# A change to a kernel

A Trainium2 kernel in Tile. Each change is traced through the code before it is run; then its result is given, and at the end why.

## The kernel

This version passes the check below. Parts that the changes do not touch are left out, as marked.

~~~python
import math
from contextlib import ExitStack
import concourse.bass as bass
import concourse.tile as tile
from concourse import mybir
from concourse.masks import make_identity
from concourse._compat import with_exitstack
F32 = mybir.dt.float32
F32R = mybir.dt.float32r
AF = mybir.ActivationFunctionType
ALU = mybir.AluOpType
AX = mybir.AxisListType
PSUM = bass.MemoryType.PSUM
DRAM = bass.MemoryType.DRAM
P = 128
EPS = 1e-5
MASKED_BIAS = -10000.0
MASK_FILL = -1e8
@with_exitstack
def decoder_layer(
    ctx: ExitStack,
    tc: tile.TileContext,
# ... lines 23 to 29 left out
    wq_t: bass.AP,
    bq: bass.AP,
    wk_t: bass.AP,
    bk: bass.AP,
# ... lines 34 to 46 left out
):
    nc = tc.nc
    T, L, E = x.shape
    KV = ctx_t.shape[2]
    M, INNER = w1.shape
    H = 16
    D = E // H
    NC = E // P
    HC = P // D
    NB = L // P
    NT = 4
    N = NT * P
    NU = L // N
    NJ = INNER // 2
# ... lines 61 to 68 stand in the diff
    def all_partitions(src, n, name, pool, dtype=F32):
        t = pool.tile([P, n], dtype, name=name)
        nc.gpsimd.dma_start(out=t, in_=src.partition_broadcast(P))
        return t
    def per_feature(src, name, pool):
        t = pool.tile([P, NC], F32, name=name)
        with nc.allow_non_contiguous_dma(reason="a bias, once"):
            nc.gpsimd.dma_start(out=t, in_=src.rearrange("(c p) -> p c", p=P))
        return t
    def column(src):
        return src.rearrange("(m o) -> m o", o=1)
    def split3(ps, lh, ll, rh, rl, n):
        for c in range(n):
            nc.tensor.matmul(ps, lh(c), rh(c), start=(c == 0), stop=False)
            nc.tensor.matmul(ps, lh(c), rl(c), start=False, stop=False)
            nc.tensor.matmul(ps, ll(c), rh(c), start=False, stop=(c == n - 1))
    ident = const.tile([P, P], F32, name="ident")
    make_identity(nc, ident)
    neg_half = const.tile([P, NT], F32, name="neg_half")
    nc.gpsimd.memset(neg_half, -0.5)
    x1 = [dram.tile([T, P, E], F32, name=f"x1_{b}") for b in range(NB)]
    wq_d = [dram.tile([P, NC, E], F32, name=f"wq_d{i}") for i in range(2)]
    wo_d = [dram.tile([P, NC, E], F32, name=f"wo_d{i}") for i in range(2)]
    win_d = [dram.tile([P, NC, 2 * M], F32, name=f"win_d{i}") for i in range(2)]
    wout_d = [dram.tile([P, E], F32, name=f"wout_d{i}") for i in range(2)]
    kt_d = [dram.tile([E, T * KV], F32, name=f"kt_d{i}") for i in range(2)]
    kx_d = dram.tile([4, T * KV], F32, name="kx_d")
    v_d = dram.tile([KV, T, E], F32, name="v_d")
    bias_d = [dram.tile([P, E], F32, name=f"bias_d{i}") for i in range(2)]
    def layernorm(xt, pool):
        stats = pool.tile([P, NT, 6], F32, name="stats")
        mv = pool.tile([P, NT, 2], F32, name="mv")
# ... lines 101 to 107 stand in the diff
        nc.vector.scalar_tensor_tensor(shift, mv[:, :, 0], -1.0, rstd, ALU.mult, ALU.mult)
        return rstd, shift
# ... lines 110 to 120 stand in the diff
        nc.vector.tensor_tensor(dl, ps, dh, ALU.subtract)
# ... lines 122 to 132 stand in the diff
            if scale == 1.0:
                nc.scalar.copy(dh, st)
                nc.gpsimd.tensor_tensor(dl, st, dh, ALU.subtract)
            else:
                nc.scalar.mul(dh, st, scale)
                nc.vector.scalar_tensor_tensor(dl, st, scale, dh, ALU.mult, ALU.subtract)
# ... lines 139 to 148 stand in the diff
        wol = wts.tile([P, NC, E], F32R, name="wol")
        for i in range(3):
            for c in range(NC):
                cols = slice(i * E, (i + 1) * E)
                split_weight(
                    qkv_wt[c * P : (c + 1) * P, cols], wh[:, c, cols], wl[:, c, cols], SCALE if i == 0 else 1.0
                )
        bqk = all_partitions(qkv_b[0 : 2 * E], 2 * E, "bqk", wts)
        nc.vector.tensor_scalar(bqk[:, 0:E], bqk[:, 0:E], SCALE, None, ALU.mult)
        def folded(bias_v, bias_o, w, name, pool, keep=None):
            bcol = per_feature(bias_v, name + "c", two)
            bc = one.tile([P, NC, P], F32, name="bc")
            nc.vector.tensor_copy(bc, bcol.unsqueeze(2).to_broadcast([P, NC, P]))
            ps = ps_mm.tile([P, E], F32, name="mm")
            for c in range(NC):
                nc.tensor.matmul(ps, bc[:, c, :], w(c), start=(c == 0), stop=(c == NC - 1))
            b = pool.tile([P, E], F32, name=name)
            nc.gpsimd.dma_start(out=b, in_=bias_o.partition_broadcast(P))
            nc.vector.tensor_tensor(b, ps, b, ALU.add)
            return b
        def split_square(src, dst):
            raw = one.tile([P, NC, E], F32, name="raw")
            nc.sync.dma_start(out=raw, in_=src.rearrange("(c p) f -> p c f", p=P))
            for c in range(NC):
                dst(c, raw[:, c, :])
            return lambda c: raw[:, c, :]
        def to_out(c, st):
            nc.scalar.copy(woh[:, c, :], st)
# ... lines 177 to 229 stand in the diff
            nc.vector.tensor_tensor(sc, sc, mx.unsqueeze(2).to_broadcast([P, T, T, H]), ALU.subtract)
            nc.scalar.activation(sc, sc, AF.Exp)
# ... lines 232 to 281 stand in the diff
                    h = stage.tile([P, E], F32R, name="sth")
                    lo = stage.tile([P, E], F32R, name="stl")
                    split_weight(wq_t[c * P : (c + 1) * P, :], h, lo, SCALE)
                    move(nc.sync, out=wq_d[0][:, c, :], in_=h)
                    move(nc.sync, out=wq_d[1][:, c, :], in_=lo)
            elif step == 1:
                def to_dram(c, st):
                    h = stage.tile([P, E], F32R, name="sth")
                    lo = stage.tile([P, E], F32R, name="stl")
                    nc.scalar.copy(h, st)
                    nc.gpsimd.tensor_tensor(lo, st, h, ALU.subtract)
                    move(nc.sync, out=wo_d[0][:, c, :], in_=h)
                    move(nc.sync, out=wo_d[1][:, c, :], in_=lo)
                w = split_square(wo_t, to_dram)
                b = folded(bv, bo, w, "b2_cross", two)
                nc.sync.dma_start(out=bias_d[0], in_=b)
            elif step == 2:
                st = stage.tile([P, NC, 2 * M], F32, name="st512")
                for i in range(2):
                    nc.sync.dma_start(
                        out=st[:, :, i * M : (i + 1) * M], in_=win.rearrange("(c p) m -> p c m", p=P)
# ... lines 303 to 305 left out
                nc.scalar.copy(h, st)
                nc.gpsimd.tensor_tensor(lo, st, h, ALU.subtract)
                move(nc.sync, out=win_d[0], in_=h)
                move(nc.sync, out=win_d[1], in_=lo)
                st = stage.tile([P, E], F32, name="st512")
                for i in range(2):
                    nc.sync.dma_start(out=st[i * M : (i + 1) * M, :], in_=wout)
                h = stage.tile([P, E], F32R, name="sth")
                lo = stage.tile([P, E], F32R, name="stl")
                nc.scalar.copy(h, st)
                nc.gpsimd.tensor_tensor(lo, st, h, ALU.subtract)
                move(nc.sync, out=wout_d[0], in_=h)
                move(nc.sync, out=wout_d[1], in_=lo)
                bcol = two.tile([P, 1], F32, name="b2c")
                nc.gpsimd.dma_start(out=bcol[0:M], in_=column(b2))
                bc = one.tile([P, NC, P], F32, name="bc")
                nc.vector.tensor_copy(bc[0:M, 0, :], bcol[0:M].to_broadcast([M, P]))
                ps = ps_mm.tile([P, E], F32, name="mm")
                nc.tensor.matmul(ps, bc[0:M, 0, :], st[0:M, :], start=True, stop=True)
                b = two.tile([P, E], F32, name="b2_cross")
                nc.gpsimd.dma_start(out=b, in_=bout.partition_broadcast(P))
                nc.vector.tensor_tensor(b, ps, b, ALU.add)
                nc.sync.dma_start(out=bias_d[1], in_=b)
            elif step == 3:
                ct = one.tile([P, NC, T * KV], F32, name="raw")
                nc.sync.dma_start(out=ct, in_=ctx_t.rearrange("(c p) t k -> p c (t k)", p=P))
                mask8 = all_partitions(mask, T * KV, "mask8", one, mybir.dt.uint8)
                valid = one.tile([P, T * KV], F32, name="valid")
                nc.vector.tensor_copy(valid, mask8)
                bk_sb = per_feature(bk, "bk_sb", one)
                fill = stage.tile([P, T * KV], F32, name="st512")
                nc.vector.tensor_scalar(fill, valid, -1.0, -MASK_FILL, ALU.add, ALU.mult)
                h = stage.tile([P, T * KV], F32R, name="sth")
                lo = stage.tile([P, T * KV], F32R, name="stl")
                nc.vector.tensor_copy(h, fill)
                nc.vector.tensor_tensor(lo, fill, h, ALU.subtract)
                move(nc.sync, out=kx_d[0:1, :], in_=h[0:1, :])
                move(nc.sync, out=kx_d[1:2, :], in_=lo[0:1, :])
                ones = stage.tile([P, T * KV], F32R, name="sth")
                nc.vector.tensor_scalar(ones, valid, 0.0, 1.0, ALU.mult, ALU.add)
                move(nc.sync, out=kx_d[2:4, :], in_=ones[0:2, :])
                for f in range(NC):
                    wk = stage.tile([P, NC, P], F32, name="st512")
                    nc.sync.dma_start(
                        out=wk, in_=wk_t[:, f * P : (f + 1) * P].rearrange("(c p) f -> p c f", p=P)
                    )
                    ps = ps_mm.tile([P, T * KV], F32, name="mm")
                    for c in range(NC):
                        nc.tensor.matmul(ps, wk[:, c, :], ct[:, c, :], start=(c == 0), stop=(c == NC - 1))
                    kf = stage.tile([P, T * KV], F32, name="st512")
                    nc.vector.scalar_tensor_tensor(kf, ps, bk_sb[:, f : f + 1], valid, ALU.add, ALU.mult)
                    h = stage.tile([P, T * KV], F32R, name="sth")
                    lo = stage.tile([P, T * KV], F32R, name="stl")
                    nc.vector.tensor_copy(h, kf)
                    nc.gpsimd.tensor_tensor(lo, kf, h, ALU.subtract)
                    move(nc.sync, out=kt_d[0][f * P : (f + 1) * P, :], in_=h)
                    move(nc.sync, out=kt_d[1][f * P : (f + 1) * P, :], in_=lo)
                for f in range(NC):
                    wv = stage.tile([P, NC, P], F32, name="st512")
                    nc.sync.dma_start(
                        out=wv, in_=wv_t[:, f * P : (f + 1) * P].rearrange("(c p) f -> p c f", p=P)
                    )
                    ps = ps_mm.tile([P, T, P], F32, name="mm")
                    for t in range(T):
                        for c in range(NC):
                            nc.tensor.matmul(
                                ps[:, t, :],
                                ct[:, c, t * KV : (t + 1) * KV],
                                wv[:, c, :],
                                start=(c == 0),
                                stop=(c == NC - 1),
                            )
# ... lines 378 to 393 stand in the diff
    def fetched(src, shape, name, dtype=F32R):
# ... lines 395 to 407 stand in the diff
    w1_sb = wts.tile([P, NJ], F32, name="w1_sb")
    b1_sb = wts.tile([P, NJ], F32, name="b1_sb")
    w2_sb = wts.tile([P, NJ], F32, name="w2_sb")
    with nc.allow_non_contiguous_dma(reason="small weights, once"):
        for i in range(2):
            rows = slice(i * M, (i + 1) * M)
            js = slice(i * NJ, (i + 1) * NJ)
            nc.gpsimd.dma_start(out=bin2[rows, :], in_=column(bin_))
# ... lines 416 to 619 stand in the diff
    from concourse.bass_utils import run_bass_kernel_spmd
    def as_is(name):
# ... lines 622 to 627 stand in the diff
        "mask": as_is("mask_BxS2_bf1").view(np.uint8).reshape(-1),
        "qkv_wt": flipped("L0_attn_qkv_w"),
# ... lines 630 to 639 stand in the diff
        "bo": as_is("L0_xattn_bo"),
        "win": as_is("L0_ffn_Win"),
        "bin_": as_is("L0_ffn_bin_"),
        "w1": as_is("L0_ffn_W1"),
        "b1": as_is("L0_ffn_b1"),
        "w2": as_is("L0_ffn_W2"),
        "b2": as_is("L0_ffn_b2"),
        "wout": as_is("L0_ffn_Wout"),
        "bout": as_is("L0_ffn_bout"),
    }
    nc = bacc.Bacc("TRN2", target_bir_lowering=False, num_devices=1)
    arrays, args = {}, []
    for name, a in given.items():
        arrays[f"in_{name}"] = a
        args.append(
            nc.dram_tensor(f"in_{name}", a.shape, mybir.dt.from_np(a.dtype), kind="ExternalInput").ap()
# ... lines 656 to 662 stand in the diff
~~~

## The check

Each version is built for the chip and then run in the instruction-level simulator with its race detector on. The run must end, and the outputs must be finite and agree with the reference within bounds. A version can fail by a data race, a semaphore race, a deadlock, NaN or inf, wrong values, a read of memory that it has not written, or a refusal by the build. The simulator fills memory that was never written with NaN and refuses most reads of bytes that still belong to an earlier tile. Tile gives a tile its slot at its first write; tiles of one tag take their slots in the order in which the code first writes them, while other ready work may be reordered; a deadlock over slots is found when the kernel is built.

## Change 1, to the kernel above

~~~diff
--- before.py
+++ after.py
@@ -61,8 +61,6 @@
     SCALE = 1.0 / math.sqrt(D)
     const = ctx.enter_context(tc.tile_pool(name="const", bufs=1))
     dram = ctx.enter_context(tc.tile_pool(name="dram", bufs=1, space=DRAM))
-    ps_mm = ctx.enter_context(tc.tile_pool(name="ps_mm", bufs=3, space=PSUM))
-    ps_tr = ctx.enter_context(tc.tile_pool(name="ps_tr", bufs=1, space=PSUM))
     def move(eng, out, in_):
         out, in_ = (a.bitcast(F32) if a.dtype == F32R else a for a in (out, in_))
         eng.dma_start(out=out, in_=in_)
@@ -101,7 +99,7 @@
         rstd = pool.tile([P, NT], F32, name="rstd")
         shift = pool.tile([P, NT], F32, name="shift")
         for i in range(NT):
-            nc.vector.bn_stats(stats[:, i, :], xt[:, i, :])
+            nc.vector.bn_stats(stats[:, i, :], xt[i])
             nc.vector.bn_aggr(mv[:, i, :], stats[:, i, :])
         nc.vector.tensor_scalar(rstd, mv[:, :, 1], EPS, None, ALU.add)
         nc.gpsimd.tensor_tensor(rstd, rstd, neg_half, ALU.pow)
@@ -110,11 +108,11 @@
     def normalised(xt, i, rstd, shift, pool):
         xn = pool.tile([P, E], F32, name="xn")
         nc.scalar.activation(
-            xn, xt[:, i, :], AF.Identity, bias=shift[:, i : i + 1], scale=rstd[:, i : i + 1]
+            xn, xt, AF.Identity, bias=shift[:, i : i + 1], scale=rstd[:, i : i + 1]
         )
         return xn
-    def transposed(dh, dl, src):
-        ps = ps_tr.tile([P, NC, P], F32, name="tr")
+    def transposed(dh, dl, src, pool, name):
+        ps = pool.tile([P, NC, P], F32, name=name)
         for c in range(NC):
             nc.tensor.transpose(ps[:, c, :], src[:, c * P : (c + 1) * P], ident)
         nc.scalar.copy(dh, ps)
@@ -122,11 +120,14 @@
     with ExitStack() as actx:
         wts = actx.enter_context(tc.tile_pool(name="wts", bufs=1))
         stage = actx.enter_context(tc.tile_pool(name="stage", bufs=2))
-        xp = actx.enter_context(tc.tile_pool(name="xp", bufs=2))
+        xp = actx.enter_context(tc.tile_pool(name="xp", bufs=10))
         one = actx.enter_context(tc.tile_pool(name="one", bufs=1))
         two = actx.enter_context(tc.tile_pool(name="two", bufs=2))
         three = actx.enter_context(tc.tile_pool(name="three", bufs=3))
-        ps_a = actx.enter_context(tc.tile_pool(name="ps_a", bufs=4, space=PSUM))
+        ps_mm = actx.enter_context(tc.tile_pool(name="ps_mm", bufs=1, space=PSUM))
+        ps_tr = actx.enter_context(tc.tile_pool(name="ps_tr", bufs=1, space=PSUM))
+        ps_a = actx.enter_context(tc.tile_pool(name="ps_a", bufs=3, space=PSUM))
+        ps_o = actx.enter_context(tc.tile_pool(name="ps_o", bufs=2, space=PSUM))
         def split_weight(src, dh, dl, scale=1.0, use=None, rows=P, n=E):
             st = stage.tile([P, n], F32, name=f"st{n}")
             nc.sync.dma_start(out=st[:rows], in_=src)
@@ -139,10 +140,13 @@
             if use is not None:
                 use(st)
         def load(b):
-            xt = xp.tile([P, T, E], F32, name="xt")
-            nc.sync.dma_start(out=xt, in_=x[:, b * P : (b + 1) * P, :].rearrange("t p e -> p t e"))
-            return xt
-        first = load(0)
+            state[b] = dict(x=[])
+            for t in range(T):
+                xt = xp.tile([P, E], F32, name="xt")
+                nc.sync.dma_start(out=xt, in_=x[t, b * P : (b + 1) * P, :])
+                state[b]["x"].append(xt)
+        state = {}
+        load(0)
         wh = wts.tile([P, NC, 3 * E], F32R, name="wh")
         wl = wts.tile([P, NC, 3 * E], F32R, name="wl")
         woh = wts.tile([P, NC, E], F32R, name="woh")
@@ -177,53 +181,63 @@
             nc.gpsimd.tensor_tensor(wol[:, c, :], st, woh[:, c, :], ALU.subtract)
         w = split_square(out_wt, to_out)
         b1_self = folded(qkv_b[2 * E : 3 * E], out_b, w, "b1_self", wts)
-        def self_attention(b, xt):
-            rstd, shift = layernorm(xt, two)
-            k = two.tile([P, T, E], F32, name="k")
-            v = two.tile([P, 6, E], F32, name="v")
-            vs = [v[:, 0, :], v[:, 1, :], v[:, 3, :], v[:, 4, :]]
-            sc = two.tile([P, T, T, H], F32, name="sc")
-            for t in range(T - 1):
-                nc.gpsimd.memset(sc[:, t, t + 1 :, :], MASKED_BIAS)
-            for t in range(T):
-                xn = normalised(xt, t, rstd, shift, two)
-                nc.gpsimd.tensor_tensor(xt[:, t, :], xt[:, t, :], b1_self, ALU.add)
-                xh = three.tile([P, NC, P], F32R, name="xh")
-                xl = three.tile([P, NC, P], F32R, name="xl")
-                transposed(xh, xl, xn)
-                q = two.tile([P, E], F32, name="q")
-                for i, dst in enumerate((q, k[:, t, :], vs[t])):
-                    ps = ps_a.tile([P, E], F32, name="mma")
-                    cols = slice(i * E, (i + 1) * E)
-                    split3(
-                        ps,
-                        lambda c: xh[:, c, :],
-                        lambda c: xl[:, c, :],
-                        lambda c: wh[:, c, cols],
-                        lambda c: wl[:, c, cols],
-                        NC,
-                    )
-                    if i == 2:
-                        nc.scalar.copy(dst, ps)
-                    else:
-                        nc.vector.tensor_tensor(dst, ps, bqk[:, cols], ALU.add)
-                for s0 in range(0, t + 1, 2):
-                    n = min(2, t + 1 - s0)
-                    prod = two.tile([P, 2, E], F32, name="prod")
-                    nc.vector.tensor_tensor(
-                        prod[:, :n, :],
-                        k[:, s0 : s0 + n, :],
-                        q.unsqueeze(1).to_broadcast([P, n, E]),
-                        ALU.mult,
-                    )
-                    nc.vector.tensor_reduce(
-                        sc[:, t, s0 : s0 + n, :],
-                        prod[:, :n, :].rearrange("p s (h d) -> p s h d", d=D),
-                        AX.X,
-                        ALU.add,
-                    )
-            nc.gpsimd.tensor_tensor(v[:, 2, :], v[:, 3, :], v[:, 4, :], ALU.add)
-            nc.gpsimd.tensor_tensor(v[:, 5, :], v[:, 1, :], v[:, 2, :], ALU.add)
+        def statistics(b):
+            state[b]["ln"] = layernorm(state[b]["x"], two)
+        def front(b, t):
+            s = state[b]
+            rstd, shift = s["ln"]
+            xn = normalised(s["x"][t], t, rstd, shift, two)
+            nc.gpsimd.tensor_tensor(s["x"][t], s["x"][t], b1_self, ALU.add)
+            xh = three.tile([P, NC, P], F32R, name="xh")
+            xl = three.tile([P, NC, P], F32R, name="xl")
+            transposed(xh, xl, xn, ps_tr, "trx")
+            s[t] = (xh, xl)
+        def scores(b, t):
+            s = state[b]
+            if t == 0:
+                s["k"] = two.tile([P, T, E], F32, name="k")
+                s["v"] = two.tile([P, 6, E], F32, name="v")
+                s["sc"] = two.tile([P, T, T, H], F32, name="sc")
+                for i in range(T - 1):
+                    nc.gpsimd.memset(s["sc"][:, i, i + 1 :, :], MASKED_BIAS)
+            k, v, sc = s["k"], s["v"], s["sc"]
+            xh, xl = s[t]
+            q = two.tile([P, E], F32, name="q")
+            for i, dst in enumerate((q, k[:, t, :], v[:, (0, 1, 3, 4)[t], :])):
+                ps = ps_a.tile([P, E], F32, name="mma")
+                cols = slice(i * E, (i + 1) * E)
+                split3(
+                    ps,
+                    lambda c: xh[:, c, :],
+                    lambda c: xl[:, c, :],
+                    lambda c: wh[:, c, cols],
+                    lambda c: wl[:, c, cols],
+                    NC,
+                )
+                if i == 2:
+                    nc.scalar.copy(dst, ps)
+                else:
+                    nc.vector.tensor_tensor(dst, ps, bqk[:, cols], ALU.add)
+            for s0 in range(0, t + 1, 2):
+                n = min(2, t + 1 - s0)
+                prod = two.tile([P, 2, E], F32, name="prod")
+                nc.vector.tensor_tensor(
+                    prod[:, :n, :],
+                    k[:, s0 : s0 + n, :],
+                    q.unsqueeze(1).to_broadcast([P, n, E]),
+                    ALU.mult,
+                )
+                nc.vector.tensor_reduce(
+                    sc[:, t, s0 : s0 + n, :],
+                    prod[:, :n, :].rearrange("p s (h d) -> p s h d", d=D),
+                    AX.X,
+                    ALU.add,
+                )
+            if t == T - 1:
+                nc.gpsimd.tensor_tensor(v[:, 2, :], v[:, 3, :], v[:, 4, :], ALU.add)
+                nc.gpsimd.tensor_tensor(v[:, 5, :], v[:, 1, :], v[:, 2, :], ALU.add)
+        def softmax(b):
+            sc = state[b]["sc"]
             mx = two.tile([P, T, H], F32, name="mx")
             sm = two.tile([P, T, H], F32, name="sm")
             nc.vector.tensor_reduce(mx, sc.rearrange("p t s h -> p t h s"), AX.X, ALU.max)
@@ -232,50 +246,49 @@
             nc.vector.tensor_reduce(sm, sc.rearrange("p t s h -> p t h s"), AX.X, ALU.add)
             nc.vector.reciprocal(sm, sm)
             nc.vector.tensor_tensor(sc, sc, sm.unsqueeze(2).to_broadcast([P, T, T, H]), ALU.mult)
-            for t in range(T):
-                at = two.tile([P, E], F32, name="at")
-                def weighted(eng, dst, s, slot, n=1):
-                    eng.tensor_tensor(
-                        dst.rearrange("p s (h d) -> p (s h) d", d=D),
-                        v[:, slot : slot + n, :].rearrange("p s (h d) -> p (s h) d", d=D),
-                        sc[:, t, s : s + n]
-                        .rearrange("p s h -> p (s h)")
-                        .unsqueeze(2)
-                        .to_broadcast([P, n * H, D]),
-                        ALU.mult,
-                    )
-                if t < 2:
-                    pr = two.tile([P, 2, E], F32, name="prg")
-                    eng = nc.gpsimd
-                    weighted(eng, pr[:, 0:1, :], 0, 0)
-                    weighted(eng, pr[:, 1:2, :], 1, 5 if t == 0 else 1)
-                    eng.tensor_tensor(at, pr[:, 0, :], pr[:, 1, :], ALU.add)
-                    if t == 1:
-                        pr = two.tile([P, 2, E], F32, name="prg")
-                        weighted(eng, pr[:, 0:1, :], 2, 2)
-                        eng.tensor_tensor(at, at, pr[:, 0, :], ALU.add)
-                else:
-                    eng = nc.vector
-                    pr = two.tile([P, 2, E], F32, name="prod")
-                    pr2 = two.tile([P, 2, E], F32, name="prod")
-                    weighted(eng, pr, 0, 0, 2)
-                    weighted(eng, pr2, 2, 3, 2)
-                    eng.tensor_tensor(pr, pr, pr2, ALU.add)
-                    eng.tensor_tensor(at, pr[:, 0, :], pr[:, 1, :], ALU.add)
-                ah = two.tile([P, NC, P], F32R, name="ah")
-                al = two.tile([P, NC, P], F32R, name="al")
-                transposed(ah, al, at)
-                ps = ps_a.tile([P, E], F32, name="mma")
-                split3(
-                    ps,
-                    lambda c: ah[:, c, :],
-                    lambda c: al[:, c, :],
-                    lambda c: woh[:, c, :],
-                    lambda c: wol[:, c, :],
-                    NC,
+        def attend(b, t):
+            s = state[b]
+            v, sc, xt = s["v"], s["sc"], s["x"][t]
+            def weighted(eng, dst, i, slot, n=1):
+                eng.tensor_tensor(
+                    dst.rearrange("p s (h d) -> p (s h) d", d=D),
+                    v[:, slot : slot + n, :].rearrange("p s (h d) -> p (s h) d", d=D),
+                    sc[:, t, i : i + n]
+                    .rearrange("p s h -> p (s h)")
+                    .unsqueeze(2)
+                    .to_broadcast([P, n * H, D]),
+                    ALU.mult,
                 )
-                nc.vector.tensor_tensor(xt[:, t, :], ps, xt[:, t, :], ALU.add)
-            nc.scalar.dma_start(out=x1[b].rearrange("t p e -> p t e"), in_=xt)
+            at = two.tile([P, 1, E], F32, name="at")
+            if t < 2:
+                eng = nc.gpsimd
+                weighted(eng, at, 0, 0)
+                for i, slot in ((1, 5),) if t == 0 else ((1, 1), (2, 2)):
+                    pr = two.tile([P, 1, E], F32, name="prg")
+                    weighted(eng, pr, i, slot)
+                    eng.tensor_tensor(at, at, pr, ALU.add)
+            else:
+                eng = nc.vector
+                pr = two.tile([P, 2, E], F32, name="prod")
+                pr2 = two.tile([P, 2, E], F32, name="prod")
+                weighted(eng, pr, 0, 0, 2)
+                weighted(eng, pr2, 2, 3, 2)
+                eng.tensor_tensor(pr, pr, pr2, ALU.add)
+                eng.tensor_tensor(at[:, 0, :], pr[:, 0, :], pr[:, 1, :], ALU.add)
+            ah = two.tile([P, NC, P], F32R, name="ah")
+            al = two.tile([P, NC, P], F32R, name="al")
+            transposed(ah, al, at[:, 0, :], ps_tr, "tra")
+            ps = ps_o.tile([P, E], F32, name="mmo")
+            split3(
+                ps,
+                lambda c: ah[:, c, :],
+                lambda c: al[:, c, :],
+                lambda c: woh[:, c, :],
+                lambda c: wol[:, c, :],
+                NC,
+            )
+            nc.vector.tensor_tensor(xt, ps, xt, ALU.add)
+            nc.sync.dma_start(out=x1[b][t], in_=xt)
         def prepare_b(step):
             if step == 0:
                 for c in range(NC):
@@ -378,16 +391,35 @@
                     vf = stage.tile([P, T, P], F32, name="st512")
                     nc.scalar.copy(vf, ps)
                     nc.sync.dma_start(out=v_d[:, :, f * P : (f + 1) * P], in_=vf)
-        for b in range(NB):
-            xt = first if b == 0 else load(b)
-            self_attention(b, xt)
-            prepare_b(b - 1)
+        statistics(0)
+        front(0, 0)
+        for b in range(NB + 1):
+            if b + 1 < NB:
+                load(b + 1)
+            for t in range(T):
+                if b < NB:
+                    if t + 1 < T:
+                        front(b, t + 1)
+                    elif b + 1 < NB:
+                        front(b + 1, 0)
+                    scores(b, t)
+                    if t == 1 and b + 1 < NB:
+                        statistics(b + 1)
+                if b > 0:
+                    attend(b - 1, t)
+            if b < NB:
+                softmax(b)
+                prepare_b(b)
     wts = ctx.enter_context(tc.tile_pool(name="wts2", bufs=1))
-    xp = ctx.enter_context(tc.tile_pool(name="xp2", bufs=2))
     xtp = ctx.enter_context(tc.tile_pool(name="xtp", bufs=3))
     one = ctx.enter_context(tc.tile_pool(name="one2", bufs=1))
     two = ctx.enter_context(tc.tile_pool(name="two2", bufs=2))
-    three = ctx.enter_context(tc.tile_pool(name="three2", bufs=3))
+    six = ctx.enter_context(tc.tile_pool(name="six2", bufs=6))
+    four = ctx.enter_context(tc.tile_pool(name="four2", bufs=4))
+    ps_mm = ctx.enter_context(tc.tile_pool(name="ps_mm2", bufs=1, space=PSUM))
+    ps_s = ctx.enter_context(tc.tile_pool(name="ps_s", bufs=2, space=PSUM))
+    ps_o = ctx.enter_context(tc.tile_pool(name="ps_o2", bufs=1, space=PSUM))
+    ps_tr = ctx.enter_context(tc.tile_pool(name="ps_tr2", bufs=1, space=PSUM))
     ps_st = ctx.enter_context(tc.tile_pool(name="ps_st", bufs=1, space=PSUM))
     ps_av = ctx.enter_context(tc.tile_pool(name="ps_av", bufs=1, space=PSUM))
     drot = ctx.enter_context(tc.tile_pool(name="drot", bufs=3, space=DRAM))
@@ -395,13 +427,253 @@
         t = wts.tile(shape, dtype, name=name)
         move(nc.sync, out=t, in_=src)
         return t
+    sel = wts.tile([P, NC, D], F32, name="sel")
+    nc.gpsimd.memset(sel, 0.0)
+    for f in range(NC):
+        nc.gpsimd.memset(sel[:, f, f : f + 1], 1.0)
+    NQ = 3
+    qs = [wts.tile([3 * D + 4, HC, N], F32R, name=f"qs{i}") for i in range(NQ)]
+    for i in range(NQ):
+        nc.vector.memset(qs[i][3 * D : 3 * D + 2].bitcast(F32), 1.0)
+    units = [(t, u) for t in range(T) for u in range(NU)]
+    US = [dict() for _ in units]
+    keys = {}
+    def fetch_keys(t, f):
+        cols = slice(t * KV, (t + 1) * KV)
+        k = one.tile([3 * D + 4, HC, KV], F32R, name=f"ks{f}")
+        for i, src in enumerate((kt_d[0], kt_d[0], kt_d[1])):
+            move(
+                nc.scalar,
+                out=k[i * D : (i + 1) * D],
+                in_=src[f * P : (f + 1) * P, cols].rearrange("(d h) k -> d h k", h=HC),
+            )
+        move(nc.scalar, out=k[3 * D :], in_=kx_d[:, cols].unsqueeze(1).to_broadcast([4, HC, KV]))
+        keys[t, f] = k
+    def front(n, i, tiles, ln, dst):
+        rstd, shift = ln
+        xn = normalised(tiles[i], i, rstd, shift, two)
+        cols = slice(i * P, (i + 1) * P)
+        transposed(dst[0][:, :, cols], dst[1][:, :, cols], xn, ps_tr, "tr")
+    def pair():
+        return xtp.tile([P, NC, N], F32R, name="xh"), xtp.tile([P, NC, N], F32R, name="xl")
+    def queries(n, f):
+        xh, xl = US[n]["xt"]
+        fs = slice(f * P, (f + 1) * P)
+        ps = ps_mm.tile([P, N], F32, name="mm")
+        split3(
+            ps,
+            lambda c: wqh[:, c, fs],
+            lambda c: wql[:, c, fs],
+            lambda c: xh[:, c, :],
+            lambda c: xl[:, c, :],
+            NC,
+        )
+        q = one.tile([P, 2, N], F32R, name="q")
+        nc.scalar.activation(q[:, 0, :], ps, AF.Identity, bias=bq_sb[:, f : f + 1])
+        nc.vector.scalar_tensor_tensor(
+            q[:, 1, :], ps, bq_sb[:, f : f + 1], q[:, 0, :], ALU.add, ALU.subtract
+        )
+        q_d = drot.tile([2, P, N], F32, name="q_d", bufs=8)
+        move(nc.sync, out=q_d.rearrange("r p n -> p r n"), in_=q)
+        US[n][f] = q_d
+    def fetch_queries(n, f):
+        q_s = qs[(n * NC + f) % NQ]
+        by_d = US[n][f].rearrange("r (d h) n -> (r d) h n", h=HC)
+        move(nc.sync, out=q_s[0 : 2 * D], in_=by_d)
+        move(nc.sync, out=q_s[2 * D : 3 * D], in_=by_d[0:D])
+    def maxima(n, f):
+        t, u = units[n]
+        q_s = qs[(n * NC + f) % NQ]
+        k_s = keys[t, f]
+        mx = two.tile([P, HC, NT], F32, name="mx")
+        for i in range(NT):
+            ps = ps_s.tile([P, HC, KV], F32, name="mms")
+            for j in range(HC):
+                nc.tensor.matmul(
+                    ps[:, j, :],
+                    q_s[0 : 3 * D + 2, j, i * P : (i + 1) * P],
+                    k_s[0 : 3 * D + 2, j, :],
+                    start=True,
+                    stop=True,
+                )
+            nc.vector.tensor_reduce(mx[:, :, i], ps, AX.X, ALU.max, negate=True)
+        tr = ps_s.tile([P, HC, KV], F32, name="mms")
+        nm = HC * NT
+        nc.tensor.transpose(tr[0:nm, 0, :], mx.rearrange("p j i -> p (j i)"), ident)
+        mh = one.tile([nm, P], F32R, name="mh")
+        ml = one.tile([nm, P], F32R, name="ml")
+        nc.scalar.copy(mh, tr[0:nm, 0, :])
+        nc.vector.tensor_tensor(ml, tr[0:nm, 0, :], mh, ALU.subtract)
+        for i, src in enumerate((mh, ml)):
+            r = 3 * D + 2 + i
+            move(nc.sync, out=q_s[r : r + 1].rearrange("o j (i n) -> o (j i) n", n=P), in_=src)
+    def values(n, f):
+        t, u = units[n]
+        s = US[n]
+        q_s = qs[(n * NC + f) % NQ]
+        k_s = keys[t, f]
+        if f == 0:
+            s["sum"] = ps_av.tile([P, N], F32, name="psum")
+            s["pa"] = []
+        pav = ps_av.tile([P, N], F32, name="pav")
+        pts = []
+        for j in range(HC):
+            st = ps_st.tile([P, N], F32, name="st")
+            nc.tensor.matmul(st, k_s[:, j, :], q_s[:, j, :], start=True, stop=True)
+            pt = six.tile([P, N], F32, name="pt")
+            nc.scalar.activation(pt, st, AF.Exp)
+            pts.append(pt)
+        for j in range(HC):
+            h = f * HC + j
+            nc.tensor.matmul(
+                pav[j * D : (j + 1) * D, :],
+                v2[:, t, h * D : (h + 1) * D],
+                pts[j],
+                start=True,
+                stop=True,
+            )
+        for j in range(HC):
+            nc.tensor.matmul(
+                s["sum"][j * D : (j + 1) * D, :],
+                sel[:, f, :],
+                pts[j],
+                start=(f == 0),
+                stop=(f == NC - 1),
+            )
+        pa = four.tile([P, N], F32, name="pa", bufs=6)
+        nc.scalar.copy(pa, pav)
+        s["pa"].append(pa)
+    def inverse_sums(n):
+        s = US[n]
+        sm = one.tile([P, N], F32, name="sm")
+        nc.scalar.copy(sm, s["sum"])
+        s_d = drot.tile([P, N], F32, name="s_d")
+        r_d = drot.tile([HC, NC, N], F32, name="r_d")
+        nc.sync.dma_start(out=s_d, in_=sm)
+        K = HC * NC * N // P // HC
+        rs = two.tile([P, HC, K], F32, name="rs")
+        wide = "j f (s k) -> (f s) j k"
+        nc.sync.dma_start(
+            out=rs, in_=s_d.rearrange("(j m) n -> j m n", j=HC)[:, 0:NC, :].rearrange(wide, k=K)
+        )
+        nc.vector.reciprocal(rs, rs)
+        nc.sync.dma_start(out=r_d.rearrange(wide, k=K), in_=rs)
+        s["rb"] = r_d
+    def reload(n):
+        t, u = units[n]
+        s = US[n]
+        s["x2"] = []
+        for i in range(NT):
+            xt = four.tile([P, E], F32, name="x2", bufs=6)
+            nc.sync.dma_start(out=xt, in_=x1[u * NT + i][t])
+            nc.gpsimd.tensor_tensor(xt, xt, b2_cross, ALU.add)
+            s["x2"].append(xt)
+    def divide(n):
+        s = US[n]
+        ah, al = s["at"] = pair()
+        for f in range(NC):
+            if f % 2 == 0:
+                rb = one.tile([P, 2, N], F32, name="rb")
+                for j in range(HC):
+                    nc.sync.dma_start(
+                        out=rb[j * D : (j + 1) * D],
+                        in_=s["rb"][j : j + 1, f : f + 2].to_broadcast([D, 2, N]),
+                    )
+            pa = s["pa"][f]
+            nc.gpsimd.tensor_tensor(pa, pa, rb[:, f % 2, :], ALU.mult)
+            nc.scalar.copy(ah[:, f, :], pa)
+            nc.gpsimd.tensor_tensor(al[:, f, :], pa, ah[:, f, :], ALU.subtract)
+    def project(n, i):
+        s = US[n]
+        ah, al = s["at"]
+        cols = slice(i * P, (i + 1) * P)
+        ps = ps_o.tile([P, E], F32, name="mmo")
+        split3(
+            ps,
+            lambda c: ah[:, c, cols],
+            lambda c: al[:, c, cols],
+            lambda c: woh2[:, c, :],
+            lambda c: wol2[:, c, :],
+            NC,
+        )
+        xt = s["x2"][i]
+        nc.vector.tensor_tensor(xt, ps, xt, ALU.add)
+    def mlp_front(n):
+        s = US[n]
+        s["ln3"] = layernorm(s["x2"], two)
+        dst = pair()
+        for i in range(NT):
+            front(n, i, s["x2"], s["ln3"], dst)
+            nc.gpsimd.tensor_tensor(s["x2"][i], s["x2"][i], b3_mlp, ALU.add)
+        s["x3"] = dst
+    def mlp(n):
+        s = US[n]
+        xh, xl = s["x3"]
+        ps = ps_o.tile([P, N], F32, name="mmo")
+        split3(
+            ps,
+            lambda c: winh[:, c, :],
+            lambda c: winl[:, c, :],
+            lambda c: xh[:, c, :],
+            lambda c: xl[:, c, :],
+            NC,
+        )
+        sv = one.tile([P, N], F32, name="sm")
+        nc.scalar.activation(sv, ps, AF.Identity, bias=bin2)
+        g = two.tile([P, N], F32, name="g")
+        for j in range(NJ):
+            w = slice(j, j + 1)
+            h = two.tile([P, N], F32, name="h")
+            nc.scalar.activation(h, sv, AF.Relu, bias=b1_sb[:, w], scale=w1_sb[:, w])
+            if j == 0:
+                nc.vector.tensor_scalar(g, h, w2_sb[:, w], None, ALU.mult)
+            else:
+                nc.vector.scalar_tensor_tensor(g, h, w2_sb[:, w], g, ALU.mult, ALU.add)
+        gh = one.tile([P, N], F32R, name="gh")
+        gl = one.tile([P, N], F32R, name="gl")
+        nc.scalar.copy(gh, g)
+        nc.gpsimd.tensor_tensor(gl, g, gh, ALU.subtract)
+        s["g"] = (gh, gl)
+    def mlp_out(n):
+        t, u = units[n]
+        s = US[n]
+        gh, gl = s["g"]
+        for i in range(NT):
+            cols = slice(i * P, (i + 1) * P)
+            ps = ps_o.tile([P, E], F32, name="mmo")
+            split3(ps, lambda c: gh[:, cols], lambda c: gl[:, cols], lambda c: wouth, lambda c: woutl, 1)
+            xt = s["x2"][i]
+            nc.vector.tensor_tensor(xt, ps, xt, ALU.add)
+            r0 = u * N + i * P
+            nc.sync.dma_start(out=out[t, r0 : r0 + P, :], in_=xt)
+    NN = len(units)
+    def ln2_load(n):
+        t, u = units[n]
+        s = US[n]
+        s["xin"] = []
+        for i in range(NT):
+            xt = four.tile([P, E], F32, name="xin")
+            nc.sync.dma_start(out=xt, in_=x1[u * NT + i][t])
+            s["xin"].append(xt)
+    def ln2(n, half):
+        s = US[n]
+        if half == 0:
+            s["ln2"] = layernorm(s["xin"], two)
+            s["xt"] = pair()
+        for i in (2 * half, 2 * half + 1):
+            front(n, i, s["xin"], s["ln2"], s["xt"])
+    ln2_load(0)
+    ln2(0, 0)
+    ln2(0, 1)
     wqh, wql = (fetched(wq_d[i], [P, NC, E], f"wq{i}") for i in range(2))
     bq_sb = per_feature(bq, "bq_sb", wts)
     nc.vector.tensor_scalar(bq_sb, bq_sb, SCALE, None, ALU.mult)
+    for f in range(NC):
+        fetch_keys(0, f)
     v2 = fetched(v_d, [KV, T, E], "v2", F32)
     b2_cross = fetched(bias_d[0], [P, E], "b2_cross", F32)
+    woh2, wol2 = (fetched(wo_d[i], [P, NC, E], f"wo{i}") for i in range(2))
     b3_mlp = fetched(bias_d[1], [P, E], "b3_mlp", F32)
-    woh2, wol2 = (fetched(wo_d[i], [P, NC, E], f"wo{i}") for i in range(2))
     winh, winl = (fetched(win_d[i], [P, NC, 2 * M], f"win{i}") for i in range(2))
     wouth, woutl = (fetched(wout_d[i], [P, E], f"wout{i}") for i in range(2))
     bin2 = wts.tile([P, 1], F32, name="bin2")
@@ -416,204 +688,45 @@
             nc.gpsimd.dma_start(out=w1_sb[rows, :], in_=w1[:, js])
             nc.gpsimd.dma_start(out=b1_sb[rows, :], in_=b1[:, js])
             nc.gpsimd.dma_start(out=w2_sb[rows, :], in_=w2[:, js])
-    sel = wts.tile([P, NC, D], F32, name="sel")
-    nc.gpsimd.memset(sel, 0.0)
-    nc.gpsimd.memset(sel[:, 0, :], 1.0)
-    nc.gpsimd.memset(sel[:, 0, 1:NC], 0.0)
-    for f in range(1, NC):
-        nc.gpsimd.memset(sel[:, f, f : f + 1], 1.0)
-    NQ = 3
-    qs = [wts.tile([3 * D + 4, HC, N], F32R, name=f"qs{i}") for i in range(NQ)]
-    for i in range(NQ):
-        nc.vector.memset(qs[i][3 * D : 3 * D + 2].bitcast(F32), 1.0)
-    def fetch_keys(t):
-        ks = []
-        cols = slice(t * KV, (t + 1) * KV)
-        for f in range(NC):
-            k = one.tile([3 * D + 4, HC, KV], F32R, name=f"ks{f}")
-            for i, src in enumerate((kt_d[0], kt_d[0], kt_d[1])):
-                move(
-                    nc.sync,
-                    out=k[i * D : (i + 1) * D],
-                    in_=src[f * P : (f + 1) * P, cols].rearrange("(h d) k -> d h k", d=D),
-                )
-            move(
-                nc.sync,
-                out=k[3 * D :], in_=kx_d[:, cols].unsqueeze(1).to_broadcast([4, HC, KV])
-            )
-            ks.append(k)
-        return ks
-    def layernorm_t(xt):
-        rstd, shift = layernorm(xt, two)
-        xh = xtp.tile([P, NC, N], F32R, name="xh")
-        xl = xtp.tile([P, NC, N], F32R, name="xl")
-        for i in range(NT):
-            xn = normalised(xt, i, rstd, shift, two)
-            cols = slice(i * P, (i + 1) * P)
-            transposed(xh[:, :, cols], xl[:, :, cols], xn)
-        return xh, xl
-    def unit(t, u, ks, count):
-        xt = xp.tile([P, NT, E], F32, name="xt")
-        for i in range(NT):
-            nc.sync.dma_start(out=xt[:, i, :], in_=x1[u * NT + i][t])
-        xh, xl = layernorm_t(xt)
-        for i in range(NT):
-            nc.gpsimd.tensor_tensor(xt[:, i, :], xt[:, i, :], b2_cross, ALU.add)
-        pa = one.tile([P, NC, N], F32, name="pa")
-        psum = ps_av.tile([P, N], F32, name="psum")
-        for f in range(NC):
-            q_s = qs[(count * NC + f) % NQ]
-            fs = slice(f * P, (f + 1) * P)
-            ps = ps_mm.tile([P, N], F32, name="mm")
-            split3(
-                ps,
-                lambda c: wqh[:, c, fs],
-                lambda c: wql[:, c, fs],
-                lambda c: xh[:, c, :],
-                lambda c: xl[:, c, :],
-                NC,
-            )
-            qh = two.tile([P, N], F32R, name="qh")
-            ql = two.tile([P, N], F32R, name="ql")
-            nc.scalar.activation(qh, ps, AF.Identity, bias=bq_sb[:, f : f + 1])
-            nc.vector.scalar_tensor_tensor(ql, ps, bq_sb[:, f : f + 1], qh, ALU.add, ALU.subtract)
-            for i, src in enumerate((qh, ql, qh)):
-                for j in range(HC):
-                    move(
-                        nc.sync,
-                        out=q_s[i * D : (i + 1) * D, j, :], in_=src[j * D : (j + 1) * D, :]
-                    )
-            mx = two.tile([P, HC, NT], F32, name="mx")
-            for i in range(NT):
-                ps = ps_mm.tile([P, HC, KV], F32, name="mm")
-                for j in range(HC):
-                    nc.tensor.matmul(
-                        ps[:, j, :],
-                        q_s[0 : 3 * D + 2, j, i * P : (i + 1) * P],
-                        ks[f][0 : 3 * D + 2, j, :],
-                        start=True,
-                        stop=True,
-                    )
-                nc.vector.tensor_reduce(mx[:, :, i], ps, AX.X, ALU.max, negate=True)
-            tr = ps_tr.tile([P, NC, P], F32, name="tr")
-            nm = HC * NT
-            nc.tensor.transpose(tr[0:nm, 0, :], mx.rearrange("p j i -> p (j i)"), ident)
-            mh = two.tile([nm, P], F32R, name="mh")
-            ml = two.tile([nm, P], F32R, name="ml")
-            nc.scalar.copy(mh, tr[0:nm, 0, :])
-            nc.vector.tensor_tensor(ml, tr[0:nm, 0, :], mh, ALU.subtract)
-            for i, src in enumerate((mh, ml)):
-                r = 3 * D + 2 + i
-                move(
-                    nc.sync,
-                    out=q_s[r : r + 1].rearrange("o j (i n) -> o (j i) n", n=P),
-                    in_=src,
-                )
-            pav = ps_av.tile([P, N], F32, name="pav")
-            pts = []
-            for g in range(HC // 2):
-                st = ps_st.tile([P, 2, N], F32, name="st")
-                for j in range(2):
-                    nc.tensor.matmul(
-                        st[:, j, :], ks[f][:, g * 2 + j, :], q_s[:, g * 2 + j, :], start=True, stop=True
-                    )
-                pt = three.tile([P, 2, N], F32, name="pt")
-                nc.scalar.activation(pt, st, AF.Exp)
-                pts.append(pt)
-            for j in range(HC):
-                h = f * HC + j
-                nc.tensor.matmul(
-                    pav[j * D : (j + 1) * D, :],
-                    v2[:, t, h * D : (h + 1) * D],
-                    pts[j // 2][:, j % 2, :],
-                    start=True,
-                    stop=True,
-                )
-            for j in range(HC):
-                nc.tensor.matmul(
-                    psum[j * D : (j + 1) * D, :],
-                    sel[:, f, :],
-                    pts[j // 2][:, j % 2, :],
-                    start=(f == 0),
-                    stop=(f == NC - 1),
-                )
-            nc.scalar.copy(pa[:, f, :], pav)
-        sm = one.tile([P, N], F32, name="sm")
-        nc.scalar.copy(sm, psum)
-        s_d = drot.tile([HC, NC, N], F32, name="s_d")
-        r_d = drot.tile([HC, NC, N], F32, name="r_d")
-        for j in range(HC):
-            nc.sync.dma_start(out=s_d[j], in_=sm[j * D : j * D + NC, :])
-        rs = two.tile([P, HC * NC * N // P], F32, name="rs")
-        wide = dict(p=P)
-        nc.sync.dma_start(out=rs, in_=s_d.rearrange("j f n -> (j f n)").rearrange("(p m) -> p m", **wide))
-        nc.vector.reciprocal(rs, rs)
-        nc.sync.dma_start(out=r_d.rearrange("j f n -> (j f n)").rearrange("(p m) -> p m", **wide), in_=rs)
-        ah = xtp.tile([P, NC, N], F32R, name="xh")
-        al = xtp.tile([P, NC, N], F32R, name="xl")
-        for g in range(NC // 2):
-            fs = slice(g * 2, g * 2 + 2)
-            rb = two.tile([P, 2, N], F32, name="rb")
-            for j in range(HC):
-                nc.sync.dma_start(
-                    out=rb[j * D : (j + 1) * D],
-                    in_=r_d[j : j + 1, fs, :].to_broadcast([D, 2, N]),
-                )
-            nc.gpsimd.tensor_tensor(pa[:, fs, :], pa[:, fs, :], rb, ALU.mult)
-            nc.scalar.copy(ah[:, fs, :], pa[:, fs, :])
-            nc.vector.tensor_tensor(al[:, fs, :], pa[:, fs, :], ah[:, fs, :], ALU.subtract)
-        for i in range(NT):
-            cols = slice(i * P, (i + 1) * P)
-            ps = ps_mm.tile([P, E], F32, name="mm")
-            split3(
-                ps,
-                lambda c: ah[:, c, cols],
-                lambda c: al[:, c, cols],
-                lambda c: woh2[:, c, :],
-                lambda c: wol2[:, c, :],
-                NC,
-            )
-            nc.vector.tensor_tensor(xt[:, i, :], ps, xt[:, i, :], ALU.add)
-        xh, xl = layernorm_t(xt)
-        for i in range(NT):
-            nc.gpsimd.tensor_tensor(xt[:, i, :], xt[:, i, :], b3_mlp, ALU.add)
-        ps = ps_mm.tile([P, N], F32, name="mm")
-        split3(
-            ps,
-            lambda c: winh[:, c, :],
-            lambda c: winl[:, c, :],
-            lambda c: xh[:, c, :],
-            lambda c: xl[:, c, :],
-            NC,
-        )
-        s = one.tile([P, N], F32, name="sm")
-        nc.scalar.activation(s, ps, AF.Identity, bias=bin2)
-        g = two.tile([P, N], F32, name="g")
-        for j in range(NJ):
-            w = slice(j, j + 1)
-            h = two.tile([P, N], F32, name="h")
-            nc.scalar.activation(h, s, AF.Relu, bias=b1_sb[:, w], scale=w1_sb[:, w])
-            if j == 0:
-                nc.vector.tensor_scalar(g, h, w2_sb[:, w], None, ALU.mult)
-            else:
-                nc.vector.scalar_tensor_tensor(g, h, w2_sb[:, w], g, ALU.mult, ALU.add)
-        gh = one.tile([P, N], F32R, name="gh")
-        gl = one.tile([P, N], F32R, name="gl")
-        nc.scalar.copy(gh, g)
-        nc.vector.tensor_tensor(gl, g, gh, ALU.subtract)
-        for i in range(NT):
-            cols = slice(i * P, (i + 1) * P)
-            ps = ps_mm.tile([P, E], F32, name="mm")
-            split3(ps, lambda c: gh[:, cols], lambda c: gl[:, cols], lambda c: wouth, lambda c: woutl, 1)
-            nc.vector.tensor_tensor(xt[:, i, :], ps, xt[:, i, :], ALU.add)
-            r0 = u * N + i * P
-            nc.sync.dma_start(out=out[t, r0 : r0 + P, :], in_=xt[:, i, :])
-    count = 0
-    for t in range(T):
-        ks = fetch_keys(t)
-        for u in range(NU):
-            unit(t, u, ks, count)
-            count += 1
+    last = NN * NC
+    for step in range(-6, last + 13):
+        def at(ahead):
+            k = step + ahead
+            return divmod(k, NC) if 0 <= k < last else (None, None)
+        def starts(ahead):
+            n, f = at(ahead)
+            return n if f == 0 else None
+        n, f = at(0)
+        if n is not None:
+            maxima(n, f)
+        n, f = at(-1)
+        if n is not None:
+            values(n, f)
+            t, u = units[n]
+            if u == NU - 1 and t + 1 < T:
+                fetch_keys(t + 1, f)
+        n, f = at(1)
+        if n is not None:
+            fetch_queries(n, f)
+        n, f = at(6)
+        if n is not None:
+            queries(n, f)
+        for ahead, do in (
+            (-5, (inverse_sums, reload)),
+            (-6, (divide,)),
+            (-7, (lambda n: project(n, 0), lambda n: project(n, 1))),
+            (-8, (lambda n: project(n, 2), lambda n: project(n, 3))),
+            (-9, (mlp_front,)),
+            (-10, (mlp,)),
+            (-12, (mlp_out,)),
+            (9, (ln2_load,)),
+            (8, (lambda n: ln2(n, 0),)),
+            (7, (lambda n: ln2(n, 1),)),
+        ):
+            n = starts(ahead)
+            if n is not None and not (ahead > 0 and n == 0):
+                for d in do:
+                    d(n)
 def kernel(**inputs):
     import numpy as np
     import concourse.bacc as bacc
@@ -622,6 +735,10 @@
         return np.ascontiguousarray(inputs[name])
     def flipped(name):
         return np.ascontiguousarray(np.transpose(np.asarray(inputs[name])))
+    def by_d(a):
+        a = np.asarray(a)
+        lead = a.shape[:-1]
+        return np.ascontiguousarray(np.swapaxes(a.reshape(*lead, 4, 4, 32), -1, -2).reshape(*lead, 512))
     given = {
         "x": as_is("x"),
         "ctx_t": np.ascontiguousarray(np.transpose(np.asarray(inputs["ctx_1024"]), (2, 0, 1))),
@@ -630,10 +747,10 @@
         "qkv_b": as_is("L0_attn_qkv_b"),
         "out_wt": flipped("L0_attn_out_w"),
         "out_b": as_is("L0_attn_out_b"),
-        "wq_t": flipped("L0_xattn_Wq"),
-        "bq": as_is("L0_xattn_bq"),
-        "wk_t": flipped("L0_xattn_Wk"),
-        "bk": as_is("L0_xattn_bk"),
+        "wq_t": by_d(flipped("L0_xattn_Wq")),
+        "bq": by_d(as_is("L0_xattn_bq")),
+        "wk_t": by_d(flipped("L0_xattn_Wk")),
+        "bk": by_d(as_is("L0_xattn_bk")),
         "wv_t": flipped("L0_xattn_Wv"),
         "bv": as_is("L0_xattn_bv"),
         "wo_t": flipped("L0_xattn_Wo"),
@@ -656,7 +773,7 @@
         )
     shape = given["x"].shape
     args.append(nc.dram_tensor("out_0", shape, F32, kind="ExternalOutput").ap())
-    with tile.TileContext(nc) as tc:
+    with tile.TileContext(nc, schedule_with_timeline_sim=True) as tc:
         decoder_layer(tc, *args)
     r = run_bass_kernel_spmd(nc, [arrays], core_ids=[0])
     return r.results[0]["out_0"]
~~~

### Trace

**Step 1. The hunks in order.**
- Pools: `ps_mm` and `ps_tr` leave the top; each phase opens its own.
- `layernorm` takes a list of `[P, E]` tiles, `normalised` one tile; `transposed` takes a pool and tag.
- Phase A pools: `xp` has 10 slots. PSUM is `ps_mm` 1, `ps_tr` (tags `trx`, `tra`), `ps_a` 3, `ps_o` 2.
- `load`: four `xt` tiles per block, in `state`.
- `self_attention` becomes `statistics`, `front`, `scores`, `softmax`, `attend`; x1 stores move to `nc.sync`.
- Phase A driver: blocks overlap; `prepare_b(b)` replaces `prepare_b(b - 1)`.
- Phase B pools: `six2`, `four2`, `ps_s`, `ps_o2` (1 slot), `ps_tr2`.
- `unit` becomes stages over `US`, driven by `step`; `sel`, key and query layouts change.
- Host: `by_d` permutes wq, bq, wk, bk. `TileContext` gets a timeline option.

**Step 2. PSUM.** Every tile here is 2 KiB per partition, one bank. Phase A: 1 + 2 + 3 + 2 = 8. Phase B: `mm` 1, `mms` 2, `mmo` 1, `tr` 1, `st` 1, `psum` and `pav` 2, in all 8. The Trainium skill's PSUM page gives 8 banks per partition, so both phases fit exactly.

**Step 3. SBUF.** In phase A, `xt` goes from 2 x 8192 to 10 x 2048 bytes (+4096) and `prg` from 2 x 4096 to 2 x 2048 (-4096): no growth.

Phase B, taking KV = 128 and M = 64:
- weights and `qs`: 78400, plus three small MLP tiles of NJ words
- `xtp`: 6 x 8192 = 49152
- `one2`: 8192 + 4096 + 1024 + 2048 + 4096 + 4096 = 23552
- `two2`: about 13312
- `pt`: 12288
- `four2`: 12288 + 12288 + 8192 = 32768
- const: 544

The sum is about 210016 against about 208 KiB. The removed set (`xp2` 16384, `pa` 8192, `qh`/`ql` 8192, `rb` 8192, and so on) comes to slightly more, so the total does not grow.

**Step 4. Phase A with 10 `xt` slots.** Can `load(b + 1)` block for ever? In trip b, blocks b-1 and b hold 8 slots, so tiles 0 and 1 of b+1 get slots and tile 2 needs tile 0 of b-1. That is freed by `nc.sync.dma_start(out=x1[b][t], in_=xt)` in `attend(b - 1, 0)`. That attend uses tags `at`, `prg`, `ah`, `al`, `tra`, `mmo`, none of which `statistics(b + 1)` or `front(b + 1, 0)` takes first. It can therefore run ahead of the waiting load. `k`, `v`, `sc` have two slots for blocks b and b-1, and `attend(b - 1, 3)` precedes `scores(b + 1, 0)`. No cycle.

**Step 5. Preparation steps.** `prepare_b(b)` runs for b = 0 to NB-1. NB is a multiple of 4, so steps 0 to 3 all run before phase B reads their DRAM tiles.

**Step 6. Layouts.** `by_d` puts feature (f, h, d) at f*128 + d*4 + h. Keys use `"(d h) k -> d h k"` and queries `"r (d h) n -> (r d) h n"`; r's stride 128N equals 32 x 4N, so the merge is exact. Query rows hold qh, ql, qh against kh, kh, kl, as before. `sel` now leaves rows 4 to 31 of each quadrant zero, yet only `[:, 0:NC, :]` reaches `reciprocal`, so no 1/0 arises. For `wide`, K = 16, s = 32, and (f s) = 128 partitions.

**Step 7. Query and key rings.** At step k, `fetch_queries` of k+1 writes `qs[(k+1)%3]`, last used by `values` of k-2 one step earlier. `q_d` lives six steps. `fetch_keys(t + 1, f)` follows the last `values` of that f and precedes the next unit's `maxima`. In order.

**Step 8. `psum`, one slot.** `values(n+1, 0)` and `inverse_sums(n)` share step 4n+5, with values first in the code. The later `nc.scalar.copy(sm, s["sum"])` needs only finished sums and the `sm` slot, which `mlp(n-2)` frees. It can run while the new sum matmul waits. Closed.

**Step 9. `pa` and `xtp`.** `pa`: at step 4n+6, unit n's four and two of n+1 are live, exactly 6, and `divide(n)` frees four. `xtp`: `ln2` spans 4n-8 to 4n-3, `divide` 4n+6 to 4n+8, `mlp_front` 4n+9 to 4n+10. At most three pairs are live at each first write.

**Step 10. `x2`, six slots.** `xt = four.tile([P, E], F32, name="x2", bufs=6)`. `reload(n)` is at ahead -5, step 4n+5; its tiles are last read by `nc.sync.dma_start(out=out[t, r0 : r0 + P, :], in_=xt)` in `mlp_out(n)`, ahead -12, step 4n+12. `reload(n+1)` comes at step 4n+9, when unit n holds four slots. With n = 0: `reload(0)` at step 5 takes four; `reload(1)` at step 9 fills the remaining two, and `x2(1,2)` must wait for a tile of unit 0, freed only by `mlp_out(0)` at step 12.

Does anything needed by `mlp_out(0)` stand behind `x2(1,2)`? At step 12 the table runs ahead -8 before -12: `project(1, 2)` (12 - 8 = 4, n = 1), `project(1, 3)`, then later `mlp_out(0)`. Both write `ps_o.tile(..., name="mmo")`, one slot (`bufs=1` in `ps_o2`).

**Step 11. Following it.** First writes of `mmo` keep code order, so `project(1, 2)` takes the bank before `mlp_out(0)`. Its matmuls need only `ah`, `al`, and weights, but the slot is freed only after `nc.vector.tensor_tensor(xt, ps, xt, ALU.add)`, which reads `x2(1,2)`. That tile's load waits for a unit 0 tile; that waits for `mlp_out(0)`, which waits for `mmo`. The ring is closed.

Could a slot come from elsewhere? Only unit 0's tiles and `x2(1,0)`, `x2(1,1)` hold slots. The latter two are freed by `mlp_out(1)` at step 16, which follows `project(1, 2)`. Reordering other ready work cannot help, as the blocked pieces are slot-ordered within their tags. T = 4 guarantees a second unit.

**Step 12. Weighing.** Layouts, bank counts and the other rings close. The `x2`/`mmo` cycle is certain on every schedule that keeps same-tag order, and it should be met at the build. The forecast is a slot deadlock.

Verdict before the run: it deadlocks (chance of passing: 6 in 100).

### Result

The version deadlocked.

~~~text
DeadlockException: Deadlock detected!
Tile x2_8276 (needed by I-8277, InstDMACopy from kernel.py::568) is waiting for a slot of tag 'x2' (without tag= or offset=, a tile's tag is its name) of pool 'four2' (bufs=6); all of that tag's slots are held by x2_7787, x2_7790, x2_7793, x2_7796, x2_8270, x2_8273.
Tile xin_9240 (needed by I-9241, InstDMACopy from kernel.py::656) is waiting for a slot of tag 'xin' (without tag= or offset=, a tile's tag is its name) of pool 'four2' (bufs=4); all of that tag's slots are held by xin_8617, xin_8619, xin_9236, xin_9238.
Tile mmo_8715 (needed by I-8716, InstMatmult from kernel.py::80) is waiting for a slot of tag 'mmo' (without tag= or offset=, a tile's tag is its name) of pool 'ps_o2' (bufs=1); all of that tag's slots are held by mmo_8701.
Tile ks0_11301 (needed by I-11302, InstDMACopy from kernel.py::66) is waiting for a slot of tag 'ks0' (without tag= or offset=, a tile's tag is its name) of pool 'one2' (bufs=1); all of that tag's slots are held by ks0_8849.
Tile ks1_11482 (needed by I-11483, InstDMACopy from kernel.py::66) is waiting for a slot of tag 'ks1' (without tag= or offset=, a tile's tag is its name) of pool 'one2' (bufs=1); all of that tag's slots are held by ks1_9030.
Tile pa_9181 (needed by I-9182, InstTensorCopy from kernel.py::544) is waiting for a slot of tag 'pa' (without tag= or offset=, a tile's tag is its name) of pool 'four2' (bufs=6); all of that tag's slots are held by pa_8239, pa_8415, pa_8563, pa_8679, pa_8847, pa_9028.
Tile ks2_11635 (needed by I-11636, InstDMACopy from kernel.py::66) is waiting for a slot of tag 'ks2' (without tag= or offset=, a tile's tag is its name) of pool 'one2' (bufs=1); all of that tag's slots are held by ks2_9183.
Tile pav_9277 (needed by I-9294, InstMatmult from kernel.py::528) is waiting for a slot of tag 'pav' (without tag= or offset=, a tile's tag is its name) of pool 'ps_av' (bufs=1); all of that tag's slots are held by pav_9156.
[cut]
~~~

## Trying a fix

Step 11 found this ring. In the message, x2_8276 is the third x2 tile of `reload(1)`, behind unit 0's four and x2_8270, x2_8273; mmo_8701 is likely `project(1, 2)`, mmo_8715 `project(1, 3)`. The message is cut. `mlp_out(0)` must take `mmo` first; two more x2 slots would exceed step 3's total.

~~~diff
--- before.py
+++ after.py
@@ -716,8 +716,8 @@
             (-6, (divide,)),
             (-7, (lambda n: project(n, 0), lambda n: project(n, 1))),
+            (-12, (mlp_out,)),
             (-8, (lambda n: project(n, 2), lambda n: project(n, 3))),
             (-9, (mlp_front,)),
             (-10, (mlp,)),
-            (-12, (mlp_out,)),
             (9, (ln2_load,)),
             (8, (lambda n: ln2(n, 0),)),
~~~

At step 4n+12, `mlp_out(n)` now writes `mmo` before `project(n + 1, 2)`. It needs only `gh`, `gl` and unit n's x2 tiles, so its stores free the slots for the waiting reload. The earlier `project(n + 1, 0)` and `project(n + 1, 1)` use the two x2 tiles that already have slots. No space is added. The waits on `pa`, `xin`, `pav` and the keys look like consequences; a second ring or a numeric fault that this one hid remains the risk. Chance of passing: 84 in 100.

The patched version passed the check.

The run confirms that `mlp_out` ahead of `project(n + 1, 2)` opens the ring, and that no other wait stops the build; the patched version was not run on a chip. The patch cures the fault and keeps the overlap of units, but both later projections now queue behind `mlp_out` for the bank. "It needs only `gh`, `gl` and unit n's x2 tiles" omits `wouth`, `woutl` and a free `mmo` bank. "would exceed step 3's total" should name the limit: 210016 + 4096 = 214112 against about 212,800, on assumed KV and M. A second `mmo` slot would need a ninth bank, and it would not open the ring: `project(1, 2)` and `project(1, 3)` would hold both slots while they wait for `x2` tiles.

## Why change 1 failed

The deciding rule is that tiles of one tag are first written in code order, a stated rule of Tile; slot counts come from the code and the message. Before the change, `unit` finished its projections and its MLP before the next unit began, so no projection of a later unit could take a bank ahead of the MLP output that had to free its input's slot.

On a chip. The build stops while the instructions are being ordered, so no program exists and nothing reaches a chip.

The trace in hindsight. The forecast was right. Steps 10 and 11 decided it, and they hold. Inputs not printed: step 3 takes KV and M, step 5 takes NB a multiple of 4, step 11 takes T = 4; the ring needs only a second unit, which the message shows. On the doubt raised in step 11, the result shows that the build found no order that frees a slot; that none exists rests on the rule of first writes within a tag. The patched version passed with the same slot counts, so the order in the table was enough to make the difference.

To carry over. When a software pipeline is staggered over units, list for each ring the steps at which a tile is taken and freed, then check that stages placed earlier in the code cannot hold every slot of a tag that a later stage needs while they wait, directly or through others, for a slot that the later stage must free.
